# A change to a kernel

A Trainium2 kernel in raw Bass. Each change is traced through the code before it is run; then its result is given, and at the end why.

## The inputs

From the reference program:

~~~python
kernel_name = 'mk_conv_preact_d1_conv_nchw64_r2_b7154a'
_drawn_inputs = setup_inputs
def setup_inputs(seed: int=0):
    np.random.seed(seed)
    _w = jnp.asarray
    def _rec_inputs():
        import jax
        import jax.numpy as jnp
        _gk = jax.random.key(seed)
        x = -7.109e-05 + 0.9999 * jax.random.normal(jax.random.fold_in(_gk, 1), (16, 32, 128, 128), jnp.float32)
        return x
    x = _rec_inputs()
    def _L0_conv_setup():
        import jax, jax.numpy as jnp
        from jax import lax
        import numpy as np
        B, C, H, W = (16, 32, 128, 128)
        K = 3
        PAD = (K - 1) // 2
        key = jax.random.key(seed)
        ks = jax.random.split(key, 5)
        x = jax.random.normal(ks[0], (B, C, H, W), dtype=jnp.float32)
        w1 = jax.random.normal(ks[1], (C * K * K, C), dtype=jnp.float32) * 0.1
        b1 = jax.random.normal(ks[2], (C * K * K,), dtype=jnp.float32) * 0.1
        fscale = jax.random.normal(ks[3], (C,), dtype=jnp.float32) * 0.1
        conv_bias = jax.random.normal(ks[4], (C,), dtype=jnp.float32) * 0.1
        return {'x': x, 'w1': w1, 'b1': b1, 'fscale': fscale, 'conv_bias': conv_bias}
    _L0_conv_all = _L0_conv_setup()
    _L0_conv_in = {k: v for k, v in _L0_conv_all.items() if k in ('w1', 'b1', 'fscale', 'conv_bias')}
    del _L0_conv_all
    return {'x': x, 'L0_conv_w1': _L0_conv_in['w1'], 'L0_conv_b1': _L0_conv_in['b1'], 'L0_conv_fscale': _L0_conv_in['fscale'], 'L0_conv_conv_bias': _L0_conv_in['conv_bias']}
def setup_inputs(seed=0):
    import zlib
    import numpy as np
    out = dict(_drawn_inputs(seed))
    spreads = {}
    factors = {}
    for name, (base, spread) in spreads.items():
        noise = np.random.default_rng([zlib.crc32(name.encode()), seed]).standard_normal(out[name].shape)
        drawn = base * np.exp(spread * noise) if base else spread * noise
        out[name] = jnp.asarray(drawn.astype(out[name].dtype))
    for name, factor in factors.items():
        out[name] = (out[name] * factor).astype(out[name].dtype)
    return out
~~~

## The kernel

This version passes the check below. Parts that the changes do not touch are left out, as marked.

~~~python
from contextlib import ExitStack
import numpy as np
import concourse.bass as bass
from concourse import mybir
F32 = mybir.dt.float32
ALU = mybir.AluOpType
ACT = mybir.ActivationFunctionType
AX_X = mybir.AxisListType.X
B, C, H, W = 16, 32, 128, 128
TAPS = 3
PARITIES, ROWS, SLOTS = 2, 16, 4
HALF = ROWS * SLOTS
PARTS = PARITIES * HALF
GROUPS = C // SLOTS
STEP = ROWS - 2
BLOCKS = (H - 2) // STEP
COLS = W // PARITIES
STRIDE = COLS + 2
SPAN = BLOCKS * COLS
BANK = 512
BANKS = 2
CUT = 5
START = BANK - CUT * COLS
LAID = BLOCKS * STRIDE
CONV_TILES = 3
LAG = 1
WARM = 240
START_AHEAD, AHEAD = 4, 6
PIECES = ((0, 1), (1, BLOCKS))
IMAGE = H * W
EPS = 1e-5
TINY = 1e-18
SETS = TAPS * TAPS
KEPT = TAPS + 1
MATRICES = GROUPS * KEPT + 1
TRIPLES = HALF // TAPS
XBUFS, OBUFS = 5, 2
LOADS = 2
STORES = 2
FIRST_LOADS = 4
PAIR = 2
PAIRS = GROUPS // PAIR
INPUTS = TAPS * C + TAPS
_AT = {}
_N = 0
for _name, _width in (("average", PARTS), ("band", HALF), ("centre", GROUPS * SETS),
                      ("spread", INPUTS), ("phase", PARTS), ("own", SLOTS), ("counts", 1)):
    _AT[_name] = (_N, _N + _width)
    _N += _width
CONST_COLS = _N
def place():
    p = np.arange(PARTS)
    return p // HALF, p % HALF // SLOTS, p % SLOTS
def phases():
    _, row, slot = place()
    return (row + slot) % TAPS
def constants():
    parity, row, slot = place()
    phase = phases()
    own = slot[:, None] == np.arange(SLOTS)[None, :]
    same = slot[:, None] == slot[None, :]
    c = np.zeros((PARTS, CONST_COLS), np.float32)
    def put(name, value):
        a, b = _AT[name]
        c[:value.shape[0], a:b] = value.reshape(value.shape[0], -1)
# ... lines 66 to 69 left out
    band = ((slot[:, None] == m % SLOTS) & (np.abs(row[:, None] - m // SLOTS) <= 1)).astype(np.float32)
    put("band", band)
    centre = np.zeros((PARTS, GROUPS, TAPS, TAPS), np.float32)
# ... lines 73 to 75 left out
    spread = np.zeros((PARTS, INPUTS), np.float32)
# ... lines 77 to 85 left out
    _, _, slot = place()
# ... lines 87 to 97 left out
    gate = np.stack([fscale.reshape(SLOTS, GROUPS)[slot], conv_bias.reshape(SLOTS, GROUPS)[slot]], axis=1)
    return wr, np.ascontiguousarray(gate.reshape(PARTS, -1))
def lay_out_image(x):
    v = x.reshape(B, SLOTS, GROUPS, H, COLS, PARITIES)
    laid = np.zeros((B, PARITIES, ROWS, SLOTS, GROUPS, BLOCKS, STRIDE), np.float32)
    for k in range(BLOCKS):
        rows = v[:, :, :, STEP * k:STEP * k + ROWS]
        laid[:, :, :, :, :, k, 1:1 + COLS] = rows.transpose(0, 5, 3, 1, 2, 4)
    return laid.reshape(B, PARTS, GROUPS * LAID)
# ... lines 107 to 110 left out
        first = 0 if k == 0 else 1
        last = ROWS if k == BLOCKS - 1 else ROWS - 1
        out[:, :, :, STEP * k + first:STEP * k + last] = v[:, :, first:last, :, :, k].transpose(0, 3, 4, 2, 5, 1)
    return out.reshape(B, C, H, W)
def build(nc, x, w1r, gate, const, out):
    with ExitStack() as ctx:
        def sb(name, shape, dt=F32):
            return ctx.enter_context(nc.sbuf_tensor(name, shape, dt))
        def ps(name, shape):
            return ctx.enter_context(nc.psum_tensor(name, shape, F32))
        def sem(name):
            return ctx.enter_context(nc.semaphore(name))
        cst = sb("cst", [PARTS, CONST_COLS])
        w1s = sb("w1s", [INPUTS, GROUPS * SETS * SLOTS])
        gates = sb("gates", [PARTS, 2, GROUPS])
# ... lines 126 to 136 left out
        def const_of(name):
            a, b = _AT[name]
            return cst[:, a:b]
# ... lines 140 to 143 left out
        pieces = sb("pieces", [PARTS, 2, GROUPS, len(PIECES), 6])
# ... lines 145 to 165 left out
        conv_ps = ps("conv_ps", [128, CONV_TILES, BANKS * BANK])
# ... lines 167 to 169 left out
        mean_ps = stat_ps[:, 0:GROUPS]
        zstats_ps = stat_ps[:, GROUPS:3 * GROUPS]
        avg_ps = stat_ps[0:INPUTS, 128:128 + PARTS]
        first_loaded = [sem(f"first_loaded{k}") for k in range(FIRST_LOADS)]
        x_loaded = [[sem(f"x_loaded{b}_{h}") for h in range(LOADS)] for b in range(XBUFS)]
        outs_free = [sem(f"outs_free{b}") for b in range(OBUFS)]
        params_loaded = sem("params_loaded")
        consts_loaded = sem("consts_loaded")
        ones_set = sem("ones_set")
        edges_zeroed = sem("edges_zeroed")
        table_loaded = sem("table_loaded")
        sides_ready = sem("sides_ready")
        usable_ready = sem("usable_ready")
        parts_ready = sem("parts_ready")
        neg_f_ready = sem("neg_f_ready")
        inv_ready = sem("inv_ready")
        last_columns_set = sem("last_columns_set")
        pieces_done = sem("pieces_done")
        counted_ready = sem("counted_ready")
# ... lines 189 to 191 left out
        neg_mean_ready = sem("neg_mean_ready")
        dev_ready = sem("dev_ready")
# ... lines 194 to 197 left out
        zstats_copied = sem("zstats_copied")
# ... lines 199 to 211 left out
        dyn_done = sem("dyn_done")
        own_dyn_ready = sem("own_dyn_ready")
        dyn_ready = sem("dyn_ready")
        sig_ready = sem("sig_ready")
        less_one_ready = sem("less_one_ready")
        tap_ready = sem("tap_ready")
# ... lines 218 to 226 left out
        def at_least(eng, s, value):
            if value > 0:
                eng.wait_ge(s, value)
        def matrix_steps(images):
            return 0 if images == 0 else 1 + PAIRS + 2 * (images - 1)
        def wait_for_x(eng, i, g):
            if i == 0:
                per = GROUPS // FIRST_LOADS
                eng.wait_ge(first_loaded[g // per], 16)
            else:
                eng.wait_ge(x_loaded[i % XBUFS][g // (GROUPS // LOADS)], 16 * (i // XBUFS + (i % XBUFS > 0)))
        @block.sync
        def _(sp):
            def load(i):
                per = GROUPS // LOADS
                for h in range(LOADS):
                    if i >= XBUFS:
                        sp.wait_ge(product_ready, GROUPS * (i - XBUFS) + per * (h + 1))
                        sp.wait_ge(linear_ready, GROUPS * (i - XBUFS) + per * (h + 1))
                    sp.dma_start(xs[:, i % XBUFS, per * h:per * (h + 1)].rearrange("p g k w -> p (g k w)"),
                                 x[i][:, per * h * LAID:per * (h + 1) * LAID]).then_inc(x_loaded[i % XBUFS][h], 16)
            def load_first():
                per = GROUPS // FIRST_LOADS
                for k in range(FIRST_LOADS):
                    sp.dma_start(xs[:, 0, per * k:per * (k + 1)].rearrange("p g k w -> p (g k w)"),
                                 x[0][:, per * k * LAID:per * (k + 1) * LAID]).then_inc(first_loaded[k], 16)
            def store(i, first, count):
                sp.dma_start(out[i][:, first * SPAN:(first + count) * SPAN],
                             outs[:, i % OBUFS, first:first + count].rearrange("p g n -> p (g n)")
                             ).then_inc(outs_free[i % OBUFS], 16)
            load_first()
            sp.dma_start(cst[:], const).then_inc(consts_loaded, 16)
            sp.dma_start(w1s[:], w1r).then_inc(params_loaded, 16)
            sp.dma_start(gates[:].rearrange("p a g -> p (a g)"), gate).then_inc(params_loaded, 16)
            for i in range(1, XBUFS):
                load(i)
            for i in range(B - 1):
                per = PAIRS // STORES
                for h in range(STORES):
                    sp.wait_ge(out_ready, PAIRS * i + per * (h + 1))
                    store(i, h * per * PAIR, per * PAIR)
                if i + XBUFS < B:
                    load(i + XBUFS)
            for k in range(PAIRS - 1):
                sp.wait_ge(out_ready, PAIRS * (B - 1) + k + 1)
                store(B - 1, k * PAIR, PAIR)
            for k in range(PAIR):
                sp.wait_ge(last_ready, k + 1)
                store(B - 1, (PAIRS - 1) * PAIR + k, 1)
            sp.wait_ge(outs_free[0], 16 * STORES * (B // 2))
            sp.wait_ge(outs_free[1], 16 * STORES * (B // 2 - 1) + 16 * (PAIRS - 1 + PAIR))
        @block.tensor
        def _(pe):
            pe.wait_ge(consts_loaded, 16)
            def mean_even(j):
                pe.wait_ge(rows_done, j + 1)
                nc.tensor.matmul(mean_ps, const_of("average")[0:HALF], row_stats[0:HALF, j % 2, :, 0],
                                 start=True, stop=False).then_inc(mean_half, 1)
            def mean_odd(j):
                pe.wait_ge(mean_half, j - 1)
                nc.tensor.matmul(mean_ps, const_of("average")[HALF:], row_stats[HALF:, j % 2, :, 0],
                                 start=False, stop=True).then_inc(mean_done, 1)
            def spread_even(j):
                pe.wait_ge(moments_ready, j + 1)
                nc.tensor.matmul(zstats_ps, const_of("average")[0:HALF], moments[0:HALF].rearrange("p a g -> p (a g)"),
                                 start=True, stop=False).then_inc(zstats_half, 1)
            def spread_odd(j):
                pe.wait_ge(zstats_half, j)
                nc.tensor.matmul(zstats_ps, const_of("average")[HALF:], moments[HALF:].rearrange("p a g -> p (a g)"),
                                 start=False, stop=True).then_inc(zstats_done, 1)
            def mean_whole(j):
                pe.wait_ge(rows_done, j + 1)
                nc.tensor.matmul(mean_ps, const_of("average"), row_stats[:, j % 2, :, 0],
                                 start=True, stop=True).then_inc(mean_done, 1)
            def spread_whole(j):
                pe.wait_ge(moments_ready, j + 1)
                nc.tensor.matmul(zstats_ps, const_of("average"), moments[:].rearrange("p a g -> p (a g)"),
                                 start=True, stop=True).then_inc(zstats_done, 1)
            def dynamics_whole(j):
                pe.wait_ge(constants_set, 1)
                pe.wait_ge(avg_rows_ready, j + 1)
                nc.tensor.matmul(dyn_ps[:, 0:GROUPS * SETS * SLOTS], avg_rows[:], w1s[:],
                                 start=True, stop=True).then_inc(dyn_done, 1)
            def averages(j):
                pe.wait_ge(avg_cols_ready, j + 1)
                nc.tensor.matmul(avg_ps, avg_cols[0:HALF], const_of("phase")[0:HALF],
                                 start=True, stop=True).then_inc(avg_rows_done, 1)
            def dynamics_first(j):
                pe.wait_ge(constants_set, 1)
                at_least(pe, matrices_ready, matrix_steps(j))
                pe.wait_ge(avg_rows_ready, j + 1)
                nc.tensor.matmul(dyn_ps[:, 0:GROUPS * SETS * SLOTS], avg_rows[0:HALF], w1s[0:HALF],
                                 start=True, stop=False).then_inc(dyn_half, 1)
            def dynamics_second(j):
                pe.wait_ge(dyn_half, j)
                nc.tensor.matmul(dyn_ps[:, 0:GROUPS * SETS * SLOTS], avg_rows[HALF:], w1s[HALF:],
                                 start=False, stop=True).then_inc(dyn_done, 1)
            banks = [(i, g, h) for i in range(B) for g in range(GROUPS) for h in range(BANKS)]
            def bank_of(i, g, h):
                a, b = ((START, BANK), (BANK, START + SPAN))[h]
                return conv_ps[:, (GROUPS * i + g) % CONV_TILES, a:b]
            def columns(i, g, h, parity, shift):
                a, b = ((0, CUT), (CUT, BLOCKS))[h]
                return xs[HALF * parity:HALF * (parity + 1), i % XBUFS, g, a:b, 1 + shift:1 + shift + COLS]
            def pair(i, g, parity, first):
                at = (KEPT * g + first) * HALF
                return taps[HALF * parity:HALF * (parity + 1), i % 2, at:at + 2 * HALF]
            def even_side(i, g, h):
                nc.tensor.matmul(bank_of(i, g, h), pair(i, g, 0, 0), columns(i, g, h, 0, 1),
                                 start=False, stop=False).then_inc(even_done, 1)
            def even_centre(i, g, h):
                nc.tensor.matmul(bank_of(i, g, h), pair(i, g, 0, 2), columns(i, g, h, 0, 0), start=True, stop=False)
            def odd_centre(i, g, h):
                pe.wait_ge(even_done, BANKS * (GROUPS * i + g) + h + 1)
                nc.tensor.matmul(bank_of(i, g, h), pair(i, g, 1, 1), columns(i, g, h, 1, 0), start=False, stop=False)
            def odd_side(i, g, h):
                mm = nc.tensor.matmul(bank_of(i, g, h), pair(i, g, 1, 3), columns(i, g, h, 1, -1), start=False, stop=True)
                if h == BANKS - 1:
                    mm.then_inc(conv_done, 1)
            def chain(i, at):
                j = i + 1
                if j < B:
                    late = 3 if j <= 2 else 0
                    if at == 3 + late:
                        averages(j)
                    if at == 5 + late:
                        dynamics_first(j)
                    if at == 6 + late:
                        dynamics_second(j)
                if i == 0 and at == 1:
                    spread_even(1)
                if i == 0 and at == 2:
                    spread_odd(1)
                if i == 1 and at == 0:
                    spread_odd(2)
                j = i + 2
                if j < B:
                    late = 3 if j == 2 else 0
                    if at == 8 + late:
                        mean_even(j)
                    if at == 9 + late:
                        mean_odd(j)
                    if at == 12 + late:
                        spread_even(j)
                    if at == 13 + late:
                        spread_odd(j)
            def keep_warm(count):
                for _ in range(count):
                    nc.tensor.matmul(conv_ps[:, CONV_TILES - 1, BANK:BANK + WARM], const_of("average")[0:HALF],
                                     cst[0:HALF, 0:WARM], start=True, stop=True)
            mean_whole(0)
            spread_whole(0)
            keep_warm(3)
            pe.wait_ge(last_columns_set, 1)
            averages(0)
            pe.wait_ge(params_loaded, 32)
            dynamics_whole(0)
            keep_warm(2)
            mean_whole(1)
            keep_warm(1)
            for n, (i, g, h) in enumerate(banks):
                chain(i, BANKS * g + h)
                if i == 0 and g % PAIR == 0 and h == 0:
                    pe.wait_ge(matrices_ready, 1 + g // PAIR + 1)
                if i > 0 and g == 0 and h == 0:
                    pe.wait_ge(matrices_ready, matrix_steps(i + 1))
                if h == 0:
                    pe.wait_ge(centred_ready, GROUPS * i + g + 1)
                    at_least(pe, product_ready, GROUPS * i + g - CONV_TILES + 1)
                even_centre(i, g, h)
# ... lines 397 to 405 left out
        def _(dve):
            def bn(j, g):
                wait_for_x(dve, j, g)
                for k, (a, b) in enumerate(PIECES):
                    ins = nc.vector.bn_stats(pieces[:, j % 2, g, k, :], xs[:, j % XBUFS, g, a:b, 1:1 + COLS])
                ins.then_inc(pieces_done, 1)
            def rows(j):
                dve.wait_ge(pieces_done, GROUPS * (j + 1))
                dve.wait_ge(counted_ready, j + 1)
                for g in range(GROUPS):
                    ins = nc.vector.bn_aggr(row_stats[:, j % 2, g, :], pieces[:, j % 2, g].rearrange("p h s -> p (h s)"))
                ins.then_inc(rows_done, 1)
            def own_taps(j):
                dve.wait_ge(dyn_done, j + 1)
                nc.vector.tensor_tensor(own_dyn[:], dyn_ps[:, 0:GROUPS * SETS * SLOTS].rearrange("p (a c) -> p a c", c=SLOTS),
                                        const_of("own").unsqueeze(1).to_broadcast([PARTS, GROUPS * SETS, SLOTS]),
                                        ALU.mult).then_inc(own_dyn_ready, 1)
                dve.wait_ge(own_dyn_ready, j + 1)
                nc.vector.tensor_reduce(dyn[:], own_dyn[:], AX_X, ALU.add).then_inc(dyn_ready, 1)
            def kept_of(j):
                return taps[:, j % 2, HALF:].rearrange("p (g k m) -> p g k m", k=KEPT, m=HALF)[:, :, 0:TAPS]
            def whole_triples(j, first, last):
                shape = [PARTS, last - first, TAPS, TRIPLES, TAPS]
                values = tap[:, first:last].rearrange("p g (k q) -> p g k q", q=TAPS)
                nc.vector.tensor_tensor(
                    kept_of(j)[:, first:last, :, 0:TRIPLES * TAPS].rearrange("p g k (a q) -> p g k a q", q=TAPS),
                    band_ps[:, 0:TRIPLES * TAPS].rearrange("p (a q) -> p a q", q=TAPS).unsqueeze(1).unsqueeze(1).to_broadcast(shape),
                    values.unsqueeze(3).to_broadcast(shape), ALU.mult).then_inc(matrices_ready, 1)
            def last_column(j):
                values = tap[:].rearrange("p g (k q) -> p g k q", q=TAPS)
                nc.vector.tensor_tensor(
                    kept_of(j)[:, :, :, HALF - 1],
                    band_ps[:, HALF - 1:HALF].unsqueeze(1).to_broadcast([PARTS, GROUPS, TAPS]),
                    values[:, :, :, (HALF - 1) % TAPS], ALU.mult).then_inc(matrices_ready, 1)
            def matrices(j):
                dve.wait_ge(tap_ready, j + 1)
                at_least(dve, conv_done, GROUPS * (j - 1))
                whole_triples(j, 0, GROUPS)
                last_column(j)
            def first_matrices():
                dve.wait_ge(tap_ready, 1)
                last_column(0)
                for k in range(PAIRS):
                    whole_triples(0, PAIR * k, PAIR * (k + 1))
            def product(i, g):
                n = GROUPS * i + g
                if g == 0:
                    dve.wait_ge(beta_ready, i + 1)
                    at_least(dve, outs_free[i % OBUFS], 16 * STORES * (i // OBUFS))
                dve.wait_ge(conv_done, n + 1)
                nc.vector.scalar_tensor_tensor(
                    out=outs[:, i % OBUFS, g].rearrange("p (k w) -> p k w", w=COLS),
                    in0=xs[:, i % XBUFS, g, :, 1:1 + COLS], scalar=beta[:, i % 2, g:g + 1],
                    in1=conv_ps[:, n % CONV_TILES, START:START + SPAN].rearrange("p (k w) -> p k w", w=COLS),
                    op0=ALU.add, op1=ALU.mult).then_inc(product_ready, 1)
            def add_last(g):
                dve.wait_ge(product_ready, GROUPS * (B - 1) + g + 1)
                dve.wait_ge(linear_ready, GROUPS * (B - 1) + g + 1)
                tile = outs[:, (B - 1) % OBUFS, g]
                nc.vector.tensor_tensor(tile, tile, linear[:, g], ALU.add).then_inc(last_ready, 1)
            for g in range(GROUPS):
                bn(0, g)
            dve.wait_ge(consts_loaded, 16)
            nc.vector.tensor_copy(band_ps, const_of("band")).then_inc(constants_set, 1)
            rows(0)
            nc.vector.tensor_copy(avg_cols[:, TAPS * C:], const_of("spread")[:, TAPS * C:]).then_inc(last_columns_set, 1)
            dve.wait_ge(neg_f_ready, 1)
            nc.vector.reciprocal(inv_neg_f[:], neg_f[:]).then_inc(inv_ready, 1)
            for g in range(GROUPS):
                bn(1, g)
            own_taps(0)
            rows(1)
            dve.wait_ge(edges_zeroed, 4)
            first_matrices()
            for g in range(START_AHEAD):
                bn(2, g)
            def bn_ahead(j, first, last):
                if j < B:
                    for g in range(first, last):
                        bn(j, g)
            for i in range(B):
                nxt, stats = i + 1 < B, i + 2 < B
                if i == 0:
                    for g in range(START_AHEAD - 1):
                        bn(2, START_AHEAD + g)
                        product(0, g)
                    bn(2, GROUPS - 1)
                    product(0, 3)
                    rows(2)
                    bn(3, 0)
                    product(0, 4)
                    own_taps(1)
                    bn(3, 1)
                    product(0, 5)
                    bn(3, 2)
                    matrices(1)
                    product(0, 6)
                    bn(3, 3)
                    product(0, 7)
                    for g in range(4, AHEAD):
                        bn(3, g)
                else:
                    bn_ahead(i + 2, AHEAD, AHEAD + 1)
                    product(i, 0)
                    bn_ahead(i + 2, AHEAD + 1, GROUPS)
                    product(i, 1)
                    bn_ahead(i + 3, 0, 1)
                    if stats:
                        rows(i + 2)
                    product(i, 2)
                    if nxt and i > 1:
                        own_taps(i + 1)
                    bn_ahead(i + 3, 1, 2)
                    product(i, 3)
                    bn_ahead(i + 3, 2, 3)
                    product(i, 4)
                    if nxt and i > 1:
                        matrices(i + 1)
                    if i == 1:
                        own_taps(2)
                    bn_ahead(i + 3, 3, 4)
                    product(i, 5)
                    bn_ahead(i + 3, 4, 5)
                    if i == 1:
                        matrices(2)
                    product(i, 6)
                    bn_ahead(i + 3, 5, AHEAD)
                    if i == B - 1:
                        add_last(GROUPS - 2)
                    product(i, 7)
            add_last(GROUPS - 1)
        @block.scalar
        def _(act):
            act.wait_ge(ones_set, 1)
            nc.scalar.activation(warm[:], ones[:, 0:1], ACT.Sigmoid).then_inc(table_loaded, 1)
            act.wait_ge(table_loaded, 1)
            def negative_mean(j):
                act.wait_ge(mean_done, j + 1)
                nc.scalar.activation(neg_mean[:, j % 2], mean_ps, ACT.Identity, scale=-1.0).then_inc(neg_mean_ready, 1)
            def centre(j, g):
                act.wait_ge(neg_mean_ready, j + 1)
                wait_for_x(act, j, g)
                nc.scalar.activation(xs[:, j % XBUFS, g, :, 1:1 + COLS], xs[:, j % XBUFS, g, :, 1:1 + COLS], ACT.Identity,
                                     bias=neg_mean[:, j % 2, g:g + 1]).then_inc(centred_ready, 1)
            def copy_stats(j):
                act.wait_ge(zstats_done, j + 1)
                nc.scalar.activation(zstats[:].rearrange("p a g -> p (a g)"), zstats_ps, ACT.Identity).then_inc(zstats_copied, 1)
            def copy_averages(j):
                act.wait_ge(avg_rows_done, j + 1)
                nc.scalar.activation(avg_rows[:], avg_ps, ACT.Identity).then_inc(avg_rows_ready, 1)
            def sigmoid(j):
                act.wait_ge(dyn_ready, j + 1)
                nc.scalar.activation(sig[:], dyn[:], ACT.Sigmoid).then_inc(sig_ready, 1)
            def linear_part(i, g):
                n = GROUPS * i + g
                if g == 0:
                    act.wait_ge(gain_ready, 2 * (i + 1))
                if g % PAIR == 0:
                    at_least(act, out_ready, PAIRS * (i - 1) + g // PAIR + 1)
                act.wait_ge(centred_ready, n + 1)
                nc.scalar.activation(linear[:, g], xs[:, i % XBUFS, g, :, 1:1 + COLS], ACT.Identity,
                                     bias=offset[:, i % 2, g:g + 1], scale=gain[:, i % 2, g:g + 1]).then_inc(linear_ready, 1)
            def count(j):
                act.wait_ge(consts_loaded, 16)
                act.wait_ge(pieces_done, GROUPS * (j + 1))
                nc.scalar.activation(pieces[:, j % 2, :, 1], pieces[:, j % 2, :, 1], ACT.Identity,
                                     scale=const_of("counts")).then_inc(counted_ready, 1)
            count(0)
            negative_mean(0)
            centre(0, 0)
            copy_stats(0)
            centre(0, 1)
            centre(0, 2)
            copy_averages(0)
            centre(0, 3)
            centre(0, 4)
            sigmoid(0)
            count(1)
            for g in range(5, GROUPS):
                centre(0, g)
            negative_mean(1)
            for i in range(B):
                nxt, stats = i + 1 < B, i + 2 < B
                for g in range(GROUPS):
                    if nxt and g == (4 if i < 2 else 2):
                        copy_averages(i + 1)
                    if stats and g == (5 if i == 0 else 3):
                        count(i + 2)
                    if nxt and i > 1 and g == 5:
                        sigmoid(i + 1)
                    if stats and i > 0 and g == 6:
                        negative_mean(i + 2)
                    if i < 2 and g == 7:
                        sigmoid(i + 1)
                    if i == 0 and g == 7:
                        negative_mean(2)
                    linear_part(i, g)
                    if nxt:
                        centre(i + 1, g)
                    if i == 0 and g == 1:
                        copy_stats(1)
                    if i == 1 and g == 0:
                        copy_stats(2)
                    if stats and i > 0 and g == 7:
                        copy_stats(i + 2)
        @block.gpsimd
        def _(pool):
            nc.gpsimd.memset(ones[:], 1.0).then_inc(ones_set, 1)
            nc.gpsimd.memset(minus_half[:], -0.5).then_inc(ones_set, 1)
            nc.gpsimd.memset(eps[:], EPS).then_inc(ones_set, 1)
            for k in range(2):
                zeros = taps[:, k, 0:GROUPS * KEPT * HALF].rearrange("p (g k m) -> p g k m", k=KEPT, m=HALF)[:, :, 0]
                nc.gpsimd.memset(zeros, 0.0).then_inc(edges_zeroed, 1)
                nc.gpsimd.memset(taps[:, k, GROUPS * KEPT * HALF:], 0.0).then_inc(edges_zeroed, 1)
            pool.wait_ge(params_loaded, 32)
            nc.gpsimd.tensor_scalar(neg_fs[:], gates[:, 0], -1.0, None, ALU.mult).then_inc(sides_ready, 1)
            nc.gpsimd.tensor_scalar(above[:], gates[:, 0], TINY, None, ALU.is_ge).then_inc(sides_ready, 1)
            nc.gpsimd.tensor_scalar(below[:], gates[:, 0], -TINY, None, ALU.is_le).then_inc(sides_ready, 1)
            pool.wait_ge(sides_ready, 3)
            nc.gpsimd.tensor_tensor(usable[:], above[:], below[:], ALU.add).then_inc(usable_ready, 1)
            pool.wait_ge(usable_ready, 1)
            nc.gpsimd.tensor_tensor(neg_fs[:], neg_fs[:], usable[:], ALU.mult).then_inc(parts_ready, 1)
            nc.gpsimd.tensor_scalar(stand_in[:], usable[:], TINY, -TINY, ALU.mult, ALU.add).then_inc(parts_ready, 1)
            pool.wait_ge(parts_ready, 2)
            nc.gpsimd.tensor_tensor(neg_f[:], neg_fs[:], stand_in[:], ALU.add).then_inc(neg_f_ready, 1)
            pool.wait_ge(ones_set, 3)
            pool.wait_ge(consts_loaded, 16)
            pool.wait_ge(neg_f_ready, 1)
            pool.wait_ge(inv_ready, 1)
            def deviation(j):
                n = numbers[:, j % 2]
                pool.wait_ge(zstats_copied, j + 1)
                nc.gpsimd.tensor_tensor(n[:, VAR], zstats[:, 1], eps[:], ALU.add).then_inc(var_ready, 1)
                pool.wait_ge(var_ready, j + 1)
                nc.gpsimd.tensor_tensor(n[:, R], n[:, VAR], minus_half[:], ALU.pow).then_inc(r_ready, 1)
            def second_moments(j):
                pool.wait_ge(rows_done, j + 1)
                pool.wait_ge(neg_mean_ready, j + 1)
                nc.gpsimd.tensor_tensor(moments[:, 0], row_stats[:, j % 2, :, 0], neg_mean[:, j % 2],
                                        ALU.add).then_inc(dev_ready, 1)
                pool.wait_ge(dev_ready, j + 1)
                nc.gpsimd.tensor_tensor(square[:], moments[:, 0], moments[:, 0], ALU.mult).then_inc(square_ready, 1)
                pool.wait_ge(square_ready, j + 1)
                nc.gpsimd.tensor_tensor(moments[:, 1], row_stats[:, j % 2, :, 1], square[:], ALU.add).then_inc(moments_ready, 1)
            def average_columns(j):
                pool.wait_ge(r_ready, j + 1)
                nc.gpsimd.tensor_tensor(avg[:], zstats[:, 0], numbers[:, j % 2, R], ALU.mult).then_inc(avg_ready, 1)
                pool.wait_ge(avg_ready, j + 1)
                nc.gpsimd.tensor_tensor(avg_cols[:, 0:TAPS * C].rearrange("p (a g) -> p a g", g=GROUPS),
                                        const_of("spread")[:, 0:TAPS * C].rearrange("p (a g) -> p a g", g=GROUPS),
                                        avg[:].unsqueeze(1).to_broadcast([PARTS, TAPS * SLOTS, GROUPS]),
                                        ALU.mult).then_inc(avg_cols_ready, 1)
            def scales(j):
                n = numbers[:, j % 2]
                nc.gpsimd.tensor_tensor(n[:, G1], neg_f[:], n[:, R], ALU.mult).then_inc(g1_ready, 1)
                nc.gpsimd.tensor_tensor(one_more[:], n[:, R], ones[:, 0:GROUPS], ALU.add).then_inc(bias_ready, 1)
                nc.gpsimd.tensor_tensor(offset[:, j % 2], gates[:, 1], neg_mean[:, j % 2], ALU.subtract).then_inc(gain_ready, 1)
                pool.wait_ge(g1_ready, j + 1)
                nc.gpsimd.tensor_tensor(roots[:], n[:, VAR:G1 + 1], n[:, R].unsqueeze(1).to_broadcast([PARTS, 2, GROUPS]),
                                        ALU.mult).then_inc(roots_ready, 1)
                nc.gpsimd.tensor_tensor(bias_part[:], n[:, G1], gates[:, 1], ALU.mult).then_inc(bias_ready, 1)
                pool.wait_ge(roots_ready, j + 1)
                nc.gpsimd.tensor_tensor(beta[:, j % 2], roots[:, 0], inv_neg_f[:], ALU.mult).then_inc(beta_ready, 1)
                pool.wait_ge(bias_ready, 2 * (j + 1))
                nc.gpsimd.tensor_tensor(gain[:, j % 2], bias_part[:], one_more[:], ALU.add).then_inc(gain_ready, 1)
            def scaled_taps(j):
                pool.wait_ge(sig_ready, j + 1)
                nc.gpsimd.tensor_tensor(less_one[:], sig[:], const_of("centre"), ALU.add).then_inc(less_one_ready, 1)
                pool.wait_ge(less_one_ready, j + 1)
                at_least(pool, matrices_ready, matrix_steps(j))
                nc.gpsimd.tensor_tensor(tap[:], less_one[:].rearrange("p (g t) -> p g t", g=GROUPS),
                                        roots[:, 1].unsqueeze(2).to_broadcast([PARTS, GROUPS, SETS]),
                                        ALU.mult).then_inc(tap_ready, 1)
            def add_pair(i, k):
                n = GROUPS * i + PAIR * (k + 1)
                pool.wait_ge(product_ready, n)
                pool.wait_ge(linear_ready, n)
                tile = outs[:, i % OBUFS, PAIR * k:PAIR * (k + 1)].rearrange("p g n -> p (g n)")
                nc.gpsimd.tensor_tensor(tile, tile, linear[:, PAIR * k:PAIR * (k + 1)].rearrange("p g n -> p (g n)"),
                                        ALU.add).then_inc(out_ready, 1)
            second_moments(0)
            deviation(0)
            average_columns(0)
            scales(0)
            scaled_taps(0)
            second_moments(1)
            deviation(1)
            average_columns(1)
            for i in range(B):
                nxt, stats = i + 1 < B, i + 2 < B
                if nxt:
                    scales(i + 1)
                add_pair(i, 0)
                if nxt and i > 1:
                    scaled_taps(i + 1)
                if stats and i > 0:
                    second_moments(i + 2)
                if i < 2:
                    scaled_taps(i + 1)
                add_pair(i, 1)
                if i == 0:
                    second_moments(2)
                if stats and i > 0:
                    deviation(i + 2)
                    average_columns(i + 2)
                add_pair(i, 2)
                if i == 0:
                    deviation(2)
                    average_columns(2)
                if i < B - 1:
                    add_pair(i, 3)
def kernel(x, L0_conv_w1, L0_conv_b1, L0_conv_fscale, L0_conv_conv_bias):
    from concourse import bacc
    from concourse.bass_utils import run_bass_kernel_spmd
    w1r, gate = lay_out_weights(np.asarray(L0_conv_w1), np.asarray(L0_conv_b1), np.asarray(L0_conv_fscale),
                                np.asarray(L0_conv_conv_bias))
    arrays = {"x": lay_out_image(np.asarray(x)), "w1r": w1r, "gate": gate, "const": constants()}
    nc = bacc.Bacc("TRN2", target_bir_lowering=False, num_devices=1)
    ins = [nc.dram_tensor(n, a.shape, mybir.dt.from_np(a.dtype), kind="ExternalInput").ap() for n, a in arrays.items()]
    out = nc.dram_tensor("out", (B, PARTS, GROUPS * SPAN), F32, kind="ExternalOutput").ap()
    build(nc, *ins, out)
    return gather_image(run_bass_kernel_spmd(nc, [arrays], core_ids=[0]).results[0]["out"])
~~~

## The check

Each version is built for the chip and then run in the instruction-level simulator with its race detector on. The run must end, and the outputs must be finite and agree with the reference within bounds. A version can fail by a data race, a semaphore race, a deadlock, NaN or inf, wrong values, a read of memory that it has not written, or a refusal by the build. The simulator fills memory that was never written with NaN and refuses most reads of bytes that still belong to an earlier tile. The race detector takes semaphore waits and drains, with what follows from them, as order. Queue order serves between TensorE's matmuls and transposes, except in the row-tile case below; on another engine it does not order a compute instruction's write after an earlier compute instruction's read, whatever the distance. It also counts as data races, when nothing orders them, two engines on one PSUM bank and 32-partition quadrant, reads included; two matmuls from different row tiles of one tiling mode into one bank and quadrant; and two Pool instructions in which different Q7 cores both read or both write the same 16 partitions, the cores being counted from each operand's start partition. A wait on an engine's compute instruction covers its earlier compute instructions. Most reads of SBUF or PSUM bytes last written under another tensor's name are refused, padding included.

## Change 1, to the kernel above

~~~diff
--- before.py
+++ after.py
@@ -26,6 +26,7 @@
 LAG = 1
 WARM = 240
 START_AHEAD, AHEAD = 4, 6
+LATE = 3
 PIECES = ((0, 1), (1, BLOCKS))
 IMAGE = H * W
 EPS = 1e-5
@@ -37,16 +38,17 @@
 XBUFS, OBUFS = 5, 2
 LOADS = 2
 STORES = 2
-FIRST_LOADS = 4
+FIRST_LOADS = 8
 PAIR = 2
 PAIRS = GROUPS // PAIR
 INPUTS = TAPS * C + TAPS
 _AT = {}
 _N = 0
-for _name, _width in (("average", PARTS), ("band", HALF), ("centre", GROUPS * SETS),
-                      ("spread", INPUTS), ("phase", PARTS), ("own", SLOTS), ("counts", 1)):
+for _name, _width in (("average", PARTS), ("counts", 1), ("band", HALF), ("centre", GROUPS * SETS),
+                      ("spread", INPUTS), ("phase", PARTS), ("own", SLOTS)):
     _AT[_name] = (_N, _N + _width)
     _N += _width
+STAT_COLS = PARTS + 1
 CONST_COLS = _N
 def place():
     p = np.arange(PARTS)
@@ -173,7 +175,9 @@
         first_loaded = [sem(f"first_loaded{k}") for k in range(FIRST_LOADS)]
         x_loaded = [[sem(f"x_loaded{b}_{h}") for h in range(LOADS)] for b in range(XBUFS)]
         outs_free = [sem(f"outs_free{b}") for b in range(OBUFS)]
-        params_loaded = sem("params_loaded")
+        gates_loaded = sem("gates_loaded")
+        weights_loaded = sem("weights_loaded")
+        stat_consts_loaded = sem("stat_consts_loaded")
         consts_loaded = sem("consts_loaded")
         ones_set = sem("ones_set")
         edges_zeroed = sem("edges_zeroed")
@@ -245,19 +249,22 @@
                         sp.wait_ge(linear_ready, GROUPS * (i - XBUFS) + per * (h + 1))
                     sp.dma_start(xs[:, i % XBUFS, per * h:per * (h + 1)].rearrange("p g k w -> p (g k w)"),
                                  x[i][:, per * h * LAID:per * (h + 1) * LAID]).then_inc(x_loaded[i % XBUFS][h], 16)
-            def load_first():
+            def load_first(first, last):
                 per = GROUPS // FIRST_LOADS
-                for k in range(FIRST_LOADS):
+                for k in range(first, last):
                     sp.dma_start(xs[:, 0, per * k:per * (k + 1)].rearrange("p g k w -> p (g k w)"),
                                  x[0][:, per * k * LAID:per * (k + 1) * LAID]).then_inc(first_loaded[k], 16)
             def store(i, first, count):
                 sp.dma_start(out[i][:, first * SPAN:(first + count) * SPAN],
                              outs[:, i % OBUFS, first:first + count].rearrange("p g n -> p (g n)")
                              ).then_inc(outs_free[i % OBUFS], 16)
-            load_first()
-            sp.dma_start(cst[:], const).then_inc(consts_loaded, 16)
-            sp.dma_start(w1s[:], w1r).then_inc(params_loaded, 16)
-            sp.dma_start(gates[:].rearrange("p a g -> p (a g)"), gate).then_inc(params_loaded, 16)
+            load_first(0, 1)
+            sp.dma_start(gates[:].rearrange("p a g -> p (a g)"), gate).then_inc(gates_loaded, 16)
+            load_first(1, FIRST_LOADS - 2)
+            sp.dma_start(cst[:, 0:STAT_COLS], const[:, 0:STAT_COLS]).then_inc(stat_consts_loaded, 16)
+            load_first(FIRST_LOADS - 2, FIRST_LOADS)
+            sp.dma_start(cst[:, STAT_COLS:], const[:, STAT_COLS:]).then_inc(consts_loaded, 16)
+            sp.dma_start(w1s[:], w1r).then_inc(weights_loaded, 16)
             for i in range(1, XBUFS):
                 load(i)
             for i in range(B - 1):
@@ -277,7 +284,7 @@
             sp.wait_ge(outs_free[1], 16 * STORES * (B // 2 - 1) + 16 * (PAIRS - 1 + PAIR))
         @block.tensor
         def _(pe):
-            pe.wait_ge(consts_loaded, 16)
+            pe.wait_ge(stat_consts_loaded, 16)
             def mean_even(j):
                 pe.wait_ge(rows_done, j + 1)
                 nc.tensor.matmul(mean_ps, const_of("average")[0:HALF], row_stats[0:HALF, j % 2, :, 0],
@@ -346,7 +353,7 @@
             def chain(i, at):
                 j = i + 1
                 if j < B:
-                    late = 3 if j <= 2 else 0
+                    late = 3 if i <= LATE else 0
                     if at == 3 + late:
                         averages(j)
                     if at == 5 + late:
@@ -357,33 +364,42 @@
                     spread_even(1)
                 if i == 0 and at == 2:
                     spread_odd(1)
-                if i == 1 and at == 0:
-                    spread_odd(2)
+                if 0 < i <= LATE and at == 0:
+                    spread_odd(i + 1)
                 j = i + 2
                 if j < B:
-                    late = 3 if j == 2 else 0
+                    late = 3 if i < LATE else 0
                     if at == 8 + late:
                         mean_even(j)
                     if at == 9 + late:
                         mean_odd(j)
                     if at == 12 + late:
                         spread_even(j)
-                    if at == 13 + late:
+                    if at == 13 and not late:
                         spread_odd(j)
-            def keep_warm(count):
-                for _ in range(count):
-                    nc.tensor.matmul(conv_ps[:, CONV_TILES - 1, BANK:BANK + WARM], const_of("average")[0:HALF],
-                                     cst[0:HALF, 0:WARM], start=True, stop=True)
+            def keep_warm(s, value, columns):
+                pe.wait_ge(s, value)
+                nc.tensor.matmul(conv_ps[:, CONV_TILES - 1, BANK:BANK + columns], const_of("average"),
+                                 cst[:, 0:columns], start=True, stop=True)
+            keep_warm(pieces_done, GROUPS - 1, STAT_COLS)
+            keep_warm(pieces_done, GROUPS, STAT_COLS)
             mean_whole(0)
+            keep_warm(neg_mean_ready, 1, STAT_COLS)
+            keep_warm(dev_ready, 1, STAT_COLS)
             spread_whole(0)
-            keep_warm(3)
+            pe.wait_ge(consts_loaded, 16)
+            keep_warm(zstats_copied, 1, WARM)
+            for k in range(3):
+                keep_warm(pieces_done, GROUPS + 4 + k, WARM)
             pe.wait_ge(last_columns_set, 1)
             averages(0)
-            pe.wait_ge(params_loaded, 32)
+            pe.wait_ge(weights_loaded, 16)
             dynamics_whole(0)
-            keep_warm(2)
+            keep_warm(dyn_done, 1, WARM)
+            keep_warm(own_dyn_ready, 1, WARM)
+            keep_warm(dyn_ready, 1, STAT_COLS)
             mean_whole(1)
-            keep_warm(1)
+            keep_warm(tap_ready, 1, STAT_COLS)
             for n, (i, g, h) in enumerate(banks):
                 chain(i, BANKS * g + h)
                 if i == 0 and g % PAIR == 0 and h == 0:
@@ -409,6 +425,11 @@
                 for k, (a, b) in enumerate(PIECES):
                     ins = nc.vector.bn_stats(pieces[:, j % 2, g, k, :], xs[:, j % XBUFS, g, a:b, 1:1 + COLS])
                 ins.then_inc(pieces_done, 1)
+            def count_first():
+                dve.wait_ge(stat_consts_loaded, 16)
+                dve.wait_ge(pieces_done, GROUPS)
+                nc.vector.tensor_scalar(pieces[:, 0, :, 1], pieces[:, 0, :, 1], const_of("counts"), None,
+                                        ALU.mult).then_inc(counted_ready, 1)
             def rows(j):
                 dve.wait_ge(pieces_done, GROUPS * (j + 1))
                 dve.wait_ge(counted_ready, j + 1)
@@ -465,9 +486,10 @@
                 nc.vector.tensor_tensor(tile, tile, linear[:, g], ALU.add).then_inc(last_ready, 1)
             for g in range(GROUPS):
                 bn(0, g)
+            count_first()
+            rows(0)
             dve.wait_ge(consts_loaded, 16)
             nc.vector.tensor_copy(band_ps, const_of("band")).then_inc(constants_set, 1)
-            rows(0)
             nc.vector.tensor_copy(avg_cols[:, TAPS * C:], const_of("spread")[:, TAPS * C:]).then_inc(last_columns_set, 1)
             dve.wait_ge(neg_f_ready, 1)
             nc.vector.reciprocal(inv_neg_f[:], neg_f[:]).then_inc(inv_ready, 1)
@@ -477,62 +499,30 @@
             rows(1)
             dve.wait_ge(edges_zeroed, 4)
             first_matrices()
-            for g in range(START_AHEAD):
-                bn(2, g)
-            def bn_ahead(j, first, last):
-                if j < B:
-                    for g in range(first, last):
-                        bn(j, g)
+            order = [(j, g) for j in range(2, B) for g in range(GROUPS)]
+            done = [0]
+            def bn_next(count):
+                for j, g in order[done[0]:done[0] + count]:
+                    bn(j, g)
+                done[0] += count
+            bn_next(START_AHEAD)
+            share = {0: (1, 1, 1, 1, 0, 0, 1, 1), 1: (2, 2, 1, 1, 0, 1, 1, 1), 2: (2, 2, 1, 1, 0, 1, 1, 1),
+                     3: (2, 1, 2, 1, 0, 1, 1, 1), 4: (1, 2, 1, 1, 1, 1, 1, 1)}
             for i in range(B):
-                nxt, stats = i + 1 < B, i + 2 < B
-                if i == 0:
-                    for g in range(START_AHEAD - 1):
-                        bn(2, START_AHEAD + g)
-                        product(0, g)
-                    bn(2, GROUPS - 1)
-                    product(0, 3)
-                    rows(2)
-                    bn(3, 0)
-                    product(0, 4)
-                    own_taps(1)
-                    bn(3, 1)
-                    product(0, 5)
-                    bn(3, 2)
-                    matrices(1)
-                    product(0, 6)
-                    bn(3, 3)
-                    product(0, 7)
-                    for g in range(4, AHEAD):
-                        bn(3, g)
-                else:
-                    bn_ahead(i + 2, AHEAD, AHEAD + 1)
-                    product(i, 0)
-                    bn_ahead(i + 2, AHEAD + 1, GROUPS)
-                    product(i, 1)
-                    bn_ahead(i + 3, 0, 1)
-                    if stats:
+                nxt, stats, late = i + 1 < B, i + 2 < B, i < LATE
+                for g in range(GROUPS):
+                    if stats and g == 4 and late:
                         rows(i + 2)
-                    product(i, 2)
-                    if nxt and i > 1:
+                    bn_next(share.get(i, (1,) * GROUPS)[g])
+                    if stats and g == 2 and not late:
+                        rows(i + 2)
+                    if nxt and g == 5:
+                        matrices(i + 1)
+                    if i == B - 1 and g == GROUPS - 1:
+                        add_last(GROUPS - 2)
+                    product(i, g)
+                    if nxt and g == 2 + (i <= LATE):
                         own_taps(i + 1)
-                    bn_ahead(i + 3, 1, 2)
-                    product(i, 3)
-                    bn_ahead(i + 3, 2, 3)
-                    product(i, 4)
-                    if nxt and i > 1:
-                        matrices(i + 1)
-                    if i == 1:
-                        own_taps(2)
-                    bn_ahead(i + 3, 3, 4)
-                    product(i, 5)
-                    bn_ahead(i + 3, 4, 5)
-                    if i == 1:
-                        matrices(2)
-                    product(i, 6)
-                    bn_ahead(i + 3, 5, AHEAD)
-                    if i == B - 1:
-                        add_last(GROUPS - 2)
-                    product(i, 7)
             add_last(GROUPS - 1)
         @block.scalar
         def _(act):
@@ -566,47 +556,43 @@
                 nc.scalar.activation(linear[:, g], xs[:, i % XBUFS, g, :, 1:1 + COLS], ACT.Identity,
                                      bias=offset[:, i % 2, g:g + 1], scale=gain[:, i % 2, g:g + 1]).then_inc(linear_ready, 1)
             def count(j):
-                act.wait_ge(consts_loaded, 16)
                 act.wait_ge(pieces_done, GROUPS * (j + 1))
                 nc.scalar.activation(pieces[:, j % 2, :, 1], pieces[:, j % 2, :, 1], ACT.Identity,
                                      scale=const_of("counts")).then_inc(counted_ready, 1)
-            count(0)
+            act.wait_ge(stat_consts_loaded, 16)
             negative_mean(0)
             centre(0, 0)
             copy_stats(0)
             centre(0, 1)
             centre(0, 2)
             copy_averages(0)
+            count(1)
             centre(0, 3)
-            centre(0, 4)
             sigmoid(0)
-            count(1)
-            for g in range(5, GROUPS):
+            for g in range(4, GROUPS):
                 centre(0, g)
             negative_mean(1)
             for i in range(B):
-                nxt, stats = i + 1 < B, i + 2 < B
+                nxt, stats, late = i + 1 < B, i + 2 < B, i < LATE
                 for g in range(GROUPS):
-                    if nxt and g == (4 if i < 2 else 2):
+                    if 0 < i <= LATE and g == 0:
+                        negative_mean(i + 1)
+                    if nxt and g == (4 if i <= LATE else 2):
                         copy_averages(i + 1)
-                    if stats and g == (5 if i == 0 else 3):
+                    if stats and g == (4 if late else 3):
                         count(i + 2)
-                    if nxt and i > 1 and g == 5:
+                    if nxt and g == (6 if i <= LATE else 5):
                         sigmoid(i + 1)
-                    if stats and i > 0 and g == 6:
+                    if stats and not late and g == 6:
                         negative_mean(i + 2)
-                    if i < 2 and g == 7:
-                        sigmoid(i + 1)
-                    if i == 0 and g == 7:
-                        negative_mean(2)
                     linear_part(i, g)
                     if nxt:
                         centre(i + 1, g)
                     if i == 0 and g == 1:
                         copy_stats(1)
-                    if i == 1 and g == 0:
-                        copy_stats(2)
-                    if stats and i > 0 and g == 7:
+                    if 0 < i <= LATE and g == 1:
+                        copy_stats(i + 1)
+                    if stats and not late and g == 7:
                         copy_stats(i + 2)
         @block.gpsimd
         def _(pool):
@@ -617,7 +603,7 @@
                 zeros = taps[:, k, 0:GROUPS * KEPT * HALF].rearrange("p (g k m) -> p g k m", k=KEPT, m=HALF)[:, :, 0]
                 nc.gpsimd.memset(zeros, 0.0).then_inc(edges_zeroed, 1)
                 nc.gpsimd.memset(taps[:, k, GROUPS * KEPT * HALF:], 0.0).then_inc(edges_zeroed, 1)
-            pool.wait_ge(params_loaded, 32)
+            pool.wait_ge(gates_loaded, 16)
             nc.gpsimd.tensor_scalar(neg_fs[:], gates[:, 0], -1.0, None, ALU.mult).then_inc(sides_ready, 1)
             nc.gpsimd.tensor_scalar(above[:], gates[:, 0], TINY, None, ALU.is_ge).then_inc(sides_ready, 1)
             nc.gpsimd.tensor_scalar(below[:], gates[:, 0], -TINY, None, ALU.is_le).then_inc(sides_ready, 1)
@@ -631,7 +617,6 @@
             pool.wait_ge(ones_set, 3)
             pool.wait_ge(consts_loaded, 16)
             pool.wait_ge(neg_f_ready, 1)
-            pool.wait_ge(inv_ready, 1)
             def deviation(j):
                 n = numbers[:, j % 2]
                 pool.wait_ge(zstats_copied, j + 1)
@@ -686,32 +671,36 @@
             second_moments(0)
             deviation(0)
             average_columns(0)
+            pool.wait_ge(inv_ready, 1)
             scales(0)
             scaled_taps(0)
             second_moments(1)
             deviation(1)
             average_columns(1)
             for i in range(B):
-                nxt, stats = i + 1 < B, i + 2 < B
-                if nxt:
+                nxt, stats, late = i + 1 < B, i + 2 < B, i < LATE
+                if 0 < i <= LATE:
+                    second_moments(i + 1)
+                if not 0 < i <= LATE and nxt:
                     scales(i + 1)
                 add_pair(i, 0)
-                if nxt and i > 1:
+                if 0 < i <= LATE:
+                    deviation(i + 1)
+                    average_columns(i + 1)
+                    scales(i + 1)
+                if nxt and i > LATE:
                     scaled_taps(i + 1)
-                if stats and i > 0:
+                if stats and not late and i > LATE:
                     second_moments(i + 2)
-                if i < 2:
+                add_pair(i, 1)
+                if nxt and i <= LATE:
                     scaled_taps(i + 1)
-                add_pair(i, 1)
-                if i == 0:
-                    second_moments(2)
-                if stats and i > 0:
+                if stats and not late:
+                    if i <= LATE:
+                        second_moments(i + 2)
                     deviation(i + 2)
                     average_columns(i + 2)
                 add_pair(i, 2)
-                if i == 0:
-                    deviation(2)
-                    average_columns(2)
                 if i < B - 1:
                     add_pair(i, 3)
 def kernel(x, L0_conv_w1, L0_conv_b1, L0_conv_fscale, L0_conv_conv_bias):
~~~

### Trace

1. Diff, in order.
- Constants: `LATE = 3`; `FIRST_LOADS` 4 to 8; "counts" moves behind "average" in `_AT`; `STAT_COLS` = 129.
- Semaphores: `params_loaded` splits into `gates_loaded` and `weights_loaded`; `stat_consts_loaded` is new.
- sync: eight first loads, gates after the first, `cst` in two parts.
- tensor: first wait moved; `chain` shifts by `LATE`; `keep_warm` takes a semaphore, a value and a width.
- vector: `count_first`; `rows(0)` before the band copy; main loop rewritten with `bn_next` and `share`.
- scalar: `count(0)` gone; `negative_mean`, `copy_stats`, `sigmoid`, `count` placed by `LATE`.
- gpsimd: waits `gates_loaded`; `inv_ready` wait moved; `second_moments`, `deviation`, `average_columns`, `scales`, `scaled_taps` placed by `LATE`.

2. First loads. `per` = 8 // 8 = 1, and `wait_for_x` uses `first_loaded[g // 1]`, indices 0..7. The calls cover 0..1, 1..6 and 6..8, each piece once. Each semaphore gets one increment of 16, matching its wait.

3. Constants in two parts. "average" is columns 0..127 and "counts" is column 128, so both lie in `cst[:, 0:129]`. Tensor and scalar wait on `stat_consts_loaded`, and so does `count_first`. The wide `keep_warm(..., WARM)` reads columns 0..239, which cross into the second part; `pe.wait_ge(consts_loaded, 16)` stands before the first of them. The narrow ones read 0..128. Pool keeps its `consts_loaded` wait before "spread" and "centre", and vector waits before "band". The bytes are covered.

4. Is `count_first` legal and ordered? It scales `pieces[:, 0, :, 1]` in SBUF by a `[P, 1]` fp32 operand after `pieces_done` reaches 8, which vector alone produces. `rows(0)` waits `counted_ready` 1. `count(1)` on scalar then brings it to 2, and scalar reaches it only after `negative_mean(0)`, hence after `rows_done` 1, so after the first increment. No mixing of increments.

5. Startup stat bank. `spread_whole(0)` follows `keep_warm(dev_ready, 1, ...)`; `dev_ready` follows `neg_mean_ready`, so scalar's read of `mean_ps` is over. `averages(0)` follows `keep_warm(zstats_copied, 1, WARM)`, so that read is over too. `keep_warm` itself writes tile 2's second bank of `conv_ps`, which nobody reads before the convolution. The band copy now follows `rows(0)`; the declaration of `band_ps` is left out, but `dynamics_whole` still waits `constants_set`.

6. Startup progress. `keep_warm(pieces_done, GROUPS + 4 + k, WARM)` needs at most 14, reached while vector does `bn(1, g)`. That stretch waits on `neg_f_ready`, which Pool gives after gates alone. `keep_warm(tap_ready, 1, ...)` needs `scaled_taps(0)`: `sigmoid(0)` follows `count(1)`, which needs `pieces_done` 16, given by vector before `own_taps(0)`. Pool's `inv_ready` wait sits before `scales(0)`, the first chain to use `inv_neg_f`. This part moves on.

7. Image 0 on tensor. With i = 0: `averages(1)` at 6, `dynamics_first(1)` at 8, `dynamics_second(1)` at 9, `spread_even(1)` at 1, `spread_odd(1)` at 2. For j = 2, `late = 3 if i < LATE`, so `mean_even(2)` comes at 11, `mean_odd(2)` at 12 and `spread_even(2)` at 12 + 3 = 15. `spread_odd(2)` moves to i = 1, at = 0.

8. Image 0 on vector. `order` starts at (2, 0); four are done ahead, then `share[0]` gives one at each of g = 0..3, so `pieces_done` reaches 24 before g = 4. `rows(2)` at g = 4 waits `counted_ready` 3; scalar's `count(2)` at g = 4 needs exactly those 24. `own_taps(1)` follows `product(0, 3)` and needs `dyn_done` 2, from tensor step 9. At step 8, group 4 requires `product_ready` 4 - 3 + 1 = 2 only, so that is met. `matrices(1)` at g = 5 needs `tap_ready` 2, which Pool gives after `add_pair(0, 1)` and `sigmoid(1)` at scalar g = 6; scalar's image 0 waits on no product. Tensor thus passes step 12 and comes to 15.

9. Who satisfies `spread_even(2)`? It opens with `pe.wait_ge(moments_ready, j + 1)`, that is, 3. `moments_ready` rises only in `second_moments`. Before the loop Pool runs `second_moments(0)` and `second_moments(1)`: value 2. In trip i = 0 the calls are `scales(1)`, `add_pair(0, 0)`, `add_pair(0, 1)`, `scaled_taps(1)`, `add_pair(0, 2)`, `add_pair(0, 3)`. The removed lines held `if i == 0: second_moments(2)` after `add_pair(0, 1)`. Its replacement is `if 0 < i <= LATE: second_moments(i + 1)` at the top of trip 1, which is behind `add_pair(0, 3)`.

10. What does `add_pair(0, 3)` need? n = 0 + 2 * 4 = 8, so `pool.wait_ge(product_ready, 8)`. The eighth increment is `product(0, 7)`, which does `dve.wait_ge(conv_done, 8)`. `conv_done` rises once per group, at `odd_side` with h = 1, so the value 8 needs the matmul of bank (0, 7, 1).

11. Could tensor issue that matmul before the wait? The loop runs `chain(i, BANKS * g + h)` first; for (0, 7, 1) that is `chain(0, 15)`, and `even_centre(0, 7, 1)` with `start=True` comes after it. The `odd_side` of the same bank accumulates onto it. Lines 397 to 405 are left out, but the group's opening matmul is printed after the chain, and a lag only moves odd parts later. The wait holds tensor's own stream, so nothing behind it starts. `conv_done` can be at most 7.

12. The cycle closes: tensor at `moments_ready` 3, Pool at `product_ready` 8, vector at `conv_done` 8, back to tensor. Can scalar break it? It may run `negative_mean(2)` at i = 1, g = 0, since `mean_odd(2)` at 12 is done, but it increments neither `moments_ready` nor `conv_done`. Sync does not either.

13. Remaining places. Trips 1 and 2 have the same shape, with `spread_even(i + 2)` at 15 against `second_moments(i + 2)` in the next Pool trip. From i = 3, `second_moments(5)` comes after `add_pair(3, 1)` and tensor wants it at 12, which needs no last group. `share` sums to 6, 9, 9, 9, 9 and then 8 each, with slices past the end empty. None of this is reached.

14. Weighing. No earlier race or unwritten read was established in steps 2 to 8. The cycle of steps 9 to 12 depends on no timing and falls in image 0. The forecast is that the kernel stops with tensor, vector and Pool waiting on one another.

Verdict before the run: it deadlocks (chance of passing: 3 in 100).

### Result

The version deadlocked.

~~~text
DeadlockException: Deadlock detected!
simulate(): machine quiescent with 35 timeline(s) still parked — deadlock:
  core 0 I-2191: parked on SemWait { wait: SyncWait { sync_type: semaphore, id: 167, ant_name: Some("conv_done"), wait_mode: sem_ge_imm, wait_value: Some(8), wait_reg: None }, receive_overhead_ns: 7 }
  core 0 I-3121: parked on SemWait { wait: SyncWait { sync_type: semaphore, id: 143, ant_name: Some("zstats_done"), wait_mode: sem_ge_imm, wait_value: Some(3), wait_reg: None }, receive_overhead_ns: 8 }
  core 0 I-357: parked on SemWait { wait: SyncWait { sync_type: semaphore, id: 141, ant_name: Some("moments_ready"), wait_mode: sem_ge_imm, wait_value: Some(3), wait_reg: None }, receive_overhead_ns: 29 }
[cut]
~~~

## Trying a fix

Steps 9 to 12 found this cycle: `conv_done` 8 is vector's `product(0, 7)`, `moments_ready` 3 is tensor's `spread_even(2)`, and `zstats_done` 3 is scalar's `copy_stats(2)` downstream. The same slip for images 3 and 4 (step 13) is mended too.

~~~diff
--- before.py
+++ after.py
@@ -365,5 +365,7 @@
                 if i == 0 and at == 2:
                     spread_odd(1)
-                if 0 < i <= LATE and at == 0:
+                if 0 < i <= LATE and at == 2:
+                    spread_even(i + 1)
+                if 0 < i <= LATE and at == 3:
                     spread_odd(i + 1)
                 j = i + 2
@@ -374,5 +376,5 @@
                     if at == 9 + late:
                         mean_odd(j)
-                    if at == 12 + late:
+                    if at == 12 and not late:
                         spread_even(j)
                     if at == 13 and not late:
~~~

Both halves now run in the trip whose Pool work makes the moments, still once per image and before `averages` at 6. Places 2 and 3 leave room for a lagged `odd_side` of the previous group 7, which place 0 likely would not. Scalar's `copy_stats` at g = 1 needs only place 3. Left-out lines 397 to 405, and a race hidden by the early stop in the rewritten vector order, are the remaining risks; the printed waits seem to cover the buffers. Chance of passing: 85 in 100.

The patched version passed the check.

The run confirms that the cycle is gone and that no race or wrong value lay behind it; the patched version was not run on a chip. The patch cures the fault. It gives up `spread_odd(i + 1)` at place 0, so less of tensor's stream lies between it and `averages(i + 1)` at 6. That place 0 would fail rests on the left-out lines 397 to 405, a guess the run did not test.

## Why change 1 failed

The rule comes from the code's own waits: on an in-order engine a wait holds back everything behind it, so its producer must not need any of that later work. Before the change, `spread_even(2)` also stood at 15, but `second_moments(2)` followed `add_pair(0, 1)`, which needs no last group. The Trainium skill's page "Debugging Trainium Hangs" names an unsatisfiable set of semaphore waits as a cause of hangs, so a chip would hang too; not run.

The trace in hindsight. The forecast was right. Steps 9 to 12 decided it, and they hold.

Step 7 is false in "`spread_odd(2)` moves to i = 1, at = 0": the earlier code already had `if i == 1 and at == 0`, since 13 + 3 = 16 was never reached.

Step 8 is false in "scalar's image 0 waits on no product". No wait names one, but `count(2)` needs `pieces_done` 24, which vector gives after `product(0, 2)`, and `sigmoid(1)` needs `dyn_ready` 2, which follows `product(0, 3)`. Neither needs group 7, so the cycle stands.

Step 11 leans on the left-out lines only for the lag. Step 13's claim that trips 1 and 2 would also deadlock was not run; the patched version mends those places with the same lines and runs through all the images.

To carry over. When a producer call moves to the next trip of one engine's loop, check that its consumer on an in-order engine does not still stand ahead of work that this trip's remaining calls wait for. Here that means following `moments_ready`, `product_ready` and `conv_done` round the last group.
